# A change to a kernel

A Trainium2 kernel in Tile. Each change is traced through the code before it is run; then its result is given, and at the end why.

## The inputs

From the reference program:

~~~python
kernel_name = 'mk_adj_seq_d2_adj_256_48dfc1'
~~~

The reference program's inputs, by name, type and shape:

~~~text
x: float32 [64, 256, 256]
adj: int32 [64, 256, 256]
L0_gnn_W1: float32 [256, 256]
L0_gnn_a1: float32 [512, 1]
L0_gnn_W2: float32 [256, 256]
L0_gnn_a2: float32 [512, 1]
L0_gnn_w_ff1: float32 [256, 1024]
L0_gnn_b_ff1: float32 [1024]
L0_gnn_w_ff2: float32 [1024, 256]
L0_gnn_b_ff2: float32 [256]
L0_gnn_g_ln1: float32 [256]
L0_gnn_b_ln1: float32 [256]
L0_gnn_g_ln2: float32 [256]
L0_gnn_b_ln2: float32 [256]
L1_gnn_Wq: float32 [256, 256]
L1_gnn_bq: float32 [256]
L1_gnn_Wk: float32 [256, 256]
L1_gnn_bk: float32 [256]
L1_gnn_Wv: float32 [4, 256, 256]
L1_gnn_bv: float32 [4, 256]
L1_gnn_Wo: float32 [256, 256]
L1_gnn_bo: float32 [256]
L1_gnn_W1: float32 [256, 1024]
L1_gnn_b1: float32 [1024]
L1_gnn_W2: float32 [1024, 256]
L1_gnn_b2: float32 [256]
L1_gnn_g1: float32 [256]
L1_gnn_beta1: float32 [256]
L1_gnn_g2: float32 [256]
L1_gnn_beta2: float32 [256]
~~~

## The kernel

This version passes the check below. Parts that the changes do not touch are left out, as marked.

~~~python
import math
from contextlib import ExitStack
import concourse.bass as bass
import concourse.tile as tile
from concourse import mybir
from concourse.masks import make_identity
from concourse._compat import with_exitstack
F32 = mybir.dt.float32
I32 = mybir.dt.int32
AF = mybir.ActivationFunctionType
ALU = mybir.AluOpType
AX = mybir.AxisListType
PSUM = bass.MemoryType.PSUM
P = 128
NEG = -9000000000000000.0
ALPHA = 0.2
# ... lines 17 to 26 left out
):
    nc = tc.nc
    B, N, F = x.shape
    FF = g_wf1.shape[1]
    NR = t_Wv.shape[0]
    H = 8
    DH = F // H
    KB = F // P
    FB = FF // P
    NB = N // P
    G = 2
    T = G * NB
    TN = G * N
    HPB = P // DH
    assert F == 256 and N == 256 and TN == 512 and DH == 32
    const = ctx.enter_context(tc.tile_pool(name="gconst", bufs=1))
    io = ctx.enter_context(tc.tile_pool(name="gio", bufs=2))
    work = ctx.enter_context(tc.tile_pool(name="gwork", bufs=2))
    psum = ctx.enter_context(tc.tile_pool(name="gpsum", bufs=1, space=PSUM))
    ctx.enter_context(nc.allow_non_contiguous_dma(reason="vectors, once"))
    def bank(name):
        return psum.tile([P, 512], F32, tag="g", name=name, bufs=3)
# ... lines 49 to 80 left out
        wt = work.tile([P, KB, F], F32, tag="h1", name=f"{name}wt", bufs=1)
# ... lines 82 to 98 left out
    wf1, wf2 = weight(g_wf1, "wf1"), weight(g_wf2, "wf2")
    bf1 = column(g_bf1, "bf1")
    lg1, lb1 = column(g_g1, "lg1"), column(g_b1, "lb1")
    lg2, lb2 = column(g_g2, "lg2"), column(g_b2, "lb2")
    rg1, rb1, rg2, rb2 = row(g_g1, "rg1"), row(g_b1, "rb1"), row(g_g2, "rg2"), row(g_b2, "rb2")
    rbf2, rbo, rbt2 = row(g_bf2, "rbf2"), row(t_bo, "rbo"), row(t_b2, "rbt2")
    wq, wk, wo = weight(t_Wq, "wq"), weight(t_Wk, "wk"), weight(t_Wo, "wo")
    bq, bk = column(t_bq, "bq"), column(t_bk, "bk")
# ... lines 107 to 111 left out
    b1 = column(t_b1, "b1")
    lg3, lb3 = column(t_g1, "lg3"), column(t_be1, "lb3")
    rg3, rb3, rg4, rb4 = row(t_g1, "rg3"), row(t_be1, "rb3"), row(t_g2, "rg4"), row(t_be2, "rb4")
# ... lines 115 to 117 left out
    def to_features(src, name, scale=None, shift=None):
        dst = work.tile([P, KB, TN], F32, tag="hT", name=name, bufs=3)
        for k in range(KB):
            ps = bank(f"{name}p{k}")
            for t in range(T):
                nc.tensor.transpose(ps[:, t * P:(t + 1) * P], src[:, t, k * P:(k + 1) * P], ident)
            if scale is None:
                nc.vector.tensor_copy(dst[:, k, :], ps)
            else:
                nc.vector.tensor_scalar(dst[:, k, :], ps, scale[:, k:k + 1], shift[:, k:k + 1],
                                        op0=ALU.mult, op1=ALU.add)
        return dst
    def adjacency(u, af):
        aT, off = [], []
# ... lines 132 to 137 left out
            a = work.tile([P, NB * N], F32, tag="aT", name=f"aT{u}_{b}", bufs=4)
# ... lines 139 to 144 left out
    def gat_weighted(u, l, hT, weights, off):
        we, wa = weights
        name = f"{u}_{l}"
        rows = bank(f"rows{name}")
        for k in range(KB):
            nc.tensor.matmul(rows, wa[:, k, :], hT[:, k, :], start=(k == 0), stop=(k == KB - 1))
        wh = work.tile([P, T, F + 1], F32, tag="wh", name=f"wh{name}")
# ... lines 152 to 164 left out
        rz = work.tile([P, T], F32, tag="rz", name=f"rz{name}")
        for b in range(G):
# ... lines 167 to 171 left out
            for t in range(b * NB, (b + 1) * NB):
                nc.scalar.activation(s[:, t, :], s[:, t, :], AF.Exp, bias=nm[:, t:t + 1],
                                     accum_out=z[:, t:t + 1])
# ... lines 175 to 179 left out
    def add_blocks(u, name, y, res, b, lhs, rhs, n):
        ps = bank(f"{name}{u}_{b}")
        for i in range(NB):
            t = b * NB + i
            for k in range(n):
                nc.tensor.matmul(ps[:, i * F:(i + 1) * F], lhs(t, k), rhs(b, k),
                                 start=(k == 0), stop=(k == n - 1))
        bt = slice(b * NB, (b + 1) * NB)
        nc.vector.tensor_tensor(y[:, bt, :].rearrange("p t f -> p (t f)"), ps,
                                res[:, bt, :].rearrange("p t f -> p (t f)"), ALU.add)
    def normed(u, l, y):
        st = work.tile([P, T, 6], F32, tag="st", name=f"st{u}_{l}")
        mv = work.tile([P, T, 2], F32, tag="mv", name=f"mv{u}_{l}")
        ve = work.tile([P, T], F32, tag="ve", name=f"ve{u}_{l}")
        rs = work.tile([P, T], F32, tag="rs", name=f"rs{u}_{l}")
        for t in range(T):
            nc.vector.bn_stats(st[:, t, :], y[:, t, :])
            nc.vector.bn_aggr(mv[:, t, :], st[:, t, :])
        nc.vector.tensor_scalar(ve, mv[:, :, 1], EPS, None, op0=ALU.add)
        nc.gpsimd.tensor_tensor(rs, ve, mhalf, ALU.pow)
        for t in range(T):
            nc.vector.tensor_scalar(y[:, t, :], y[:, t, :], mv[:, t, 0:1], rs[:, t:t + 1],
                                    op0=ALU.subtract, op1=ALU.mult)
        return y
    def affine(u, l, xn, g, b):
        r = work.tile([P, T, F], F32, tag="res", name=f"res{u}_{l}")
        nc.gpsimd.tensor_mul(r, xn, g[:, None, :].to_broadcast([P, T, F]))
        nc.gpsimd.tensor_add(r, r, b[:, None, :].to_broadcast([P, T, F]))
        return r
    def feed_forward(u, l, hT, wi, bi, func, wo_, res):
        h1 = work.tile([P, FB, TN], F32, tag="h1", name=f"h1{u}_{l}", bufs=1)
# ... lines 211 to 221 left out
    def attention(u, hT, aT):
        qk = []
# ... lines 224 to 232 left out
        q, k_ = qk
# ... lines 234 to 245 left out
        def weighted(b, h):
            m, a = divmod(h, HPB)
            hp = slice(a * DH, (a + 1) * DH)
# ... lines 249 to 258 left out
            for i in range(NB):
                nc.scalar.activation(e[:, i, :], ps[:, i, :], AF.Exp, bias=nm[:, 0, i:i + 1],
                                     scale=isd, accum_out=nm[:, 1, i:i + 1])
# ... lines 262 to 264 left out
        def applied(b, h, e, po):
            m, a = divmod(h, HPB)
            hp = slice(a * DH, (a + 1) * DH)
# ... lines 268 to 295 left out
    with tc.For_i(0, B // G, 1) as at:
        u = "g"
        xs, af = load(at)
        aT, off = adjacency(u, af)
        hT = to_features(xs, f"xT{u}")
        att, whs = gat_weighted(u, 0, hT, gat1, off)
        hT = work.tile([P, KB, TN], F32, tag="hT", name=f"gT{u}", bufs=3)
# ... lines 303 to 318 left out
        hT = to_features(xn, f"h1T{u}", lg1, lb1)
# ... lines 320 to 322 left out
        hT = to_features(xn, f"h2T{u}", lg2, lb2)
# ... lines 324 to 330 left out
        hT = to_features(xn, f"h3T{u}", lg3, lb3)
# ... lines 332 to 344 left out
):
    nc = tc.nc
    B, N, F = x.shape
    FF = g_wf1.shape[1]
    H = 8
    DH = F // H
    KB = F // P
    FB = FF // P
    NB = N // P
    G = 2
    T = G * NB
    TN = G * N
    NG = B // G
    HPB = P // DH
    WX = F + 4
    WH = F + 2
    assert F == 256 and N == 256 and TN == 512 and DH == 32
    const = ctx.enter_context(tc.tile_pool(name="const", bufs=1))
    io = ctx.enter_context(tc.tile_pool(name="io", bufs=2))
    work = ctx.enter_context(tc.tile_pool(name="work", bufs=2))
    psum = ctx.enter_context(tc.tile_pool(name="psum", bufs=1, space=PSUM))
    ctx.enter_context(nc.allow_non_contiguous_dma(reason="vectors, once"))
    def bank(name):
        return psum.tile([P, 512], F32, tag="g", name=name, bufs=6)
    Q = P // 32
    def load_x(u):
        xq = io.tile([P, KB, TN], F32, tag="xq", name=f"xq{u}", bufs=1)
        xu = x[G * u:G * (u + 1)].rearrange("b (n r) (k q c) -> q k r (b n) c", r=32, k=KB, c=32)
        for q in range(Q):
            for k in range(KB):
                nc.sync.dma_start(xq[q * 32:(q + 1) * 32, k, :].rearrange("r (n c) -> r n c", c=32), xu[q, k])
        g[u].update(xq=xq)
    def load_rows(u):
        y = io.tile([P, T, F], F32, tag="y", name=f"y{u}", bufs=4)
        nc.sync.dma_start(y, x[G * u:G * (u + 1)].rearrange("b (c p) f -> p (b c) f", p=P))
        g[u].update(y=y)
    def load_adjacency(u):
        aq = io.tile([P, T, N], I32, tag="aq", name=f"aq{u}", bufs=1)
        au = adj[G * u:G * (u + 1)].rearrange("b (n r) (j q c) -> q b r j n c", r=32, j=NB, c=32)
        for q in range(Q):
            for b in range(G):
                nc.sync.dma_start(
                    aq[q * 32:(q + 1) * 32, b * NB:(b + 1) * NB, :].rearrange("r j (n c) -> r j n c", c=32),
                    au[q, b])
        g[u].update(aq=aq)
    def load_first():
        h1 = work.tile([P, FB, TN], F32, tag="h1", name="first", bufs=1)
# ... lines 392 to 405 left out
    lowg = const.tile([P, T], F32, name="lowg")
# ... lines 407 to 414 left out
    def columns(vs, name, queue, tag):
        ns = [v.shape[0] // P for v in vs]
        rows = work.tile([P, KB, TN], F32, tag=tag, name=f"{name}r", bufs=1)[:, 0, 0:P]
        t = const.tile([P, sum(ns)], F32, name=name)
        at, views = 0, []
# ... lines 420 to 423 left out
        ps = bank(f"{name}p")
# ... lines 425 to 433 left out
    def gat_weights():
        w1s = work.tile([P, KB, F], F32, tag="hT", name="gw1")
        nc.scalar.dma_start(w1s, g_W1.rearrange("(c p) f -> p c f", p=P))
        w2e = work.tile([P, KB, WX], F32, tag="wh", name="gw2e")
# ... lines 438 to 466 left out
    wf1, wf2 = weight(g_wf1, "wf1"), weight(g_wf2, "wf2")
    lg1, lb1, bf1, lg2, lb2, bq, bk, lg3, lb3, b1 = columns(
        (g_g1, g_b1, g_bf1, g_g2, g_b2, t_bq, t_bk, t_g1, t_be1, t_b1), "cols", nc.scalar, "q")
    rg1, rb1, rg2, rb2 = row(g_g1, "rg1"), row(g_b1, "rb1"), row(g_g2, "rg2"), row(g_b2, "rb2")
    wq, wk, wo = weight(t_Wq, "wq"), weight(t_Wk, "wk"), weight(t_Wo, "wo")
# ... lines 472 to 478 left out
    rg3, rb3, rg4, rb4 = row(t_g1, "rg3"), row(t_be1, "rb3"), row(t_g2, "rg4"), row(t_be2, "rb4")
    def seven(w, name):
        h = FF // 2
        a11, a12, a21, a22 = (w[:, k, o * h:(o + 1) * h] for o in range(2) for k in range(2))
        s1, s2, s4 = (const.tile([P, h], F32, name=f"{name}s{n}") for n in (1, 2, 4))
        nc.gpsimd.tensor_tensor(s1, a21, a22, ALU.add)
        nc.gpsimd.tensor_tensor(s2, s1, a11, ALU.subtract)
        nc.gpsimd.tensor_tensor(s4, a12, s2, ALU.subtract)
        nc.gpsimd.tensor_tensor(a21, a11, a21, ALU.subtract)
        return a11, a12, a22, s1, s2, a21, s4
    def seven_out(w, name):
        h = F // 2
        b11, b12, b21, b22 = (w[:, k * FB // 2:(k + 1) * FB // 2, o * h:(o + 1) * h]
                              for k in range(2) for o in range(2))
        t1, t2, t4 = (const.tile([P, FB // 2, h], F32, name=f"{name}t{n}") for n in (1, 2, 4))
        nc.gpsimd.tensor_tensor(t1, b12, b11, ALU.subtract)
        nc.gpsimd.tensor_tensor(t2, b22, t1, ALU.subtract)
        nc.gpsimd.tensor_tensor(t4, b21, t2, ALU.subtract)
        nc.gpsimd.tensor_tensor(b12, b22, b12, ALU.subtract)
        return b11, b21, b22, t1, t2, b12, t4
    def shifted(w, blocks, shift, bias, name):
        ps = bank(f"{name}sp{blocks[0]}")
        for f in blocks:
            for k in range(KB):
                nc.tensor.matmul(ps[:, f:f + 1], w[:, k, f * P:(f + 1) * P], shift[:, k:k + 1],
                                 start=(k == 0), stop=(k == KB - 1))
        fs = slice(blocks[0], blocks[-1] + 1)
        nc.vector.tensor_tensor(bias[:, fs], bias[:, fs], ps[:, fs], ALU.add)
# ... lines 507 to 519 stand in the diff
            scaled(w, lg2)
        yield
        ps = bank("rbvp")
        for k in range(KB):
            nc.tensor.matmul(ps, lb2[:, k:k + 1].to_broadcast([P, P]), wv[:, k].rearrange("p r f -> p (r f)"),
                             start=(k == 0), stop=(k == KB - 1))
        nc.vector.tensor_tensor(rbv, rbv, ps, ALU.add)
        scaled(wv.rearrange("p c r f -> p c (r f)"), lg2)
        shifted(w1, range(FB // 2), lb3, b1, "b1")
        yield
        shifted(w1, range(FB // 2, FB), lb3, b1, "b1")
        scaled(w1, lg3)
        w1s.extend(seven(w1, "w1"))
        w2s.extend(seven_out(w2, "w2"))
        yield
    fold = folding()
    rows = work.tile([P, T, 2 * F], F32, tag="v", name="rows", bufs=1)
    for n, (rb, v) in enumerate(((rb1, g_bf2), (rb2, t_bo), (rb3, t_b2))):
        nc.gpsimd.tensor_add(rb, rb, row(v, None, rows[:, n, :F]))
    mark = {}
    def behind(*names):
        stack = ExitStack()
        for n in names:
            stack.enter_context(tc.issue_after(mark[n].ins))
        return stack
    def to_features(src, name):
        dst = work.tile([P, KB, TN], F32, tag="hT", name=name)
        for k in range(KB):
            ps = bank(f"{name}p{k}")
            for t in range(T):
                nc.tensor.transpose(ps[:, t * P:(t + 1) * P], src[:, t, k * P:(k + 1) * P], ident)
            (nc.vector.tensor_copy if k else nc.scalar.copy)(dst[:, k, :], ps)
        return [dst[:, k] for k in range(KB)]
    def adjacency(u, aq):
        aT = work.tile([P, T, N], I32, tag="aT", name=f"aT{u}")
        nc.vector.transpose(aT.rearrange("p t n -> p (t n)"), aq.rearrange("p t n -> p (t n)"))
        return aT
    def normed_features(u, l, xn, natural=False, queues=(nc.sync,)):
        yt = work.tile([P, Q, KB, T, 32], F32, tag="yt", name=f"yt{u}_{l}", bufs=1)
# ... lines 559 to 563 left out
            hT = work.tile([P, KB, TN], F32, tag="hT", name=f"hT{u}_{l}")
# ... lines 565 to 570 left out
        hT = work.tile([P, Q, KB, T, 32], F32, tag="hT", name=f"hT{u}_{l}")
# ... lines 572 to 581 left out
    def early_first(z):
        d = g[z]
        d["aT"] = work.tile([P, T, N], I32, tag="aT", name=f"aT{z}")
        for b in range(G):
# ... lines 586 to 590 left out
            nc.scalar.copy(d["aT"][:, b * NB:(b + 1) * NB, :].rearrange("p t n -> p (t n)"), ps)
        d["xT"] = to_features(d["y"], f"xT{z}")
    def checked(u, aq):
        a = aq.rearrange("p t n -> p (t n)")
        nc.vector.scalar_tensor_tensor(a, a, 1.0, a, op0=ALU.subtract, op1=ALU.mult,
                                       accum_out=other[:, u:u + 1])
    def projected(u, hT, blocks, xp):
        if xp is None:
            xp = work.tile([P, T, WX], F32, tag="wh", name=f"xp{u}")
        for t in blocks:
            ps = bank(f"xpp{u}_{t}")
# ... lines 602 to 604 left out
            nc.scalar.copy(xp[:, t, :], ps[:, :WX])
        return xp
    def score_rows(u, l, wh, c):
        rows = bank(f"rows{u}_{l}")
        for t in range(T):
# ... lines 610 to 637 stand in the diff
        for t in blocks:
            b, i = divmod(t, NB)
            ps = bank(f"hpp{u}_{t}")
            for j in range(NB):
                nc.tensor.matmul(ps[:, :WH], s[:, b * NB + j, i * P:(i + 1) * P],
                                 xp[:, b * NB + j, :WH], start=(j == 0), stop=(j == NB - 1))
            nc.scalar.copy(hp[:, t, :WH], ps[:, :WH])
        return hp
    def add_blocks(u, name, y, b, lhs, rhs, n):
        ps = bank(f"{name}{u}_{b}")
        for i in range(NB):
            t = b * NB + i
            for k in range(n):
                nc.tensor.matmul(ps[:, i * F:(i + 1) * F], lhs(t, k), rhs(b, k),
                                 start=(k == 0), stop=(k == n - 1))
        yb = y[:, b * NB:(b + 1) * NB, :].rearrange("p t f -> p (t f)")
        mark["summed"] = nc.vector.tensor_tensor(yb, ps, yb, ALU.add)
    def normed(u, l, y, blocks=range(T)):
        applied_norm(y, *norm(u, l, y, blocks))
# ... lines 657 to 663 stand in the diff
        for t in blocks:
            nc.vector.bn_stats(st[:, t, :], y[:, t, :])
            nc.vector.bn_aggr(mv[:, t, :], st[:, t, :])
        nc.gpsimd.tensor_scalar(rs[:, bt], mv[:, bt, 1], EPS, 0.0, op0=ALU.add, op1=ALU.add)
        nc.gpsimd.tensor_tensor(rs[:, bt], rs[:, bt], mhalf[:, bt], ALU.pow)
        if l == 3:
            nc.gpsimd.tensor_add(high[:, bt], high[:, bt], mv[:, bt, 0])
        return blocks, mv, rs, nm
    def applied_norm(y, blocks, mv, rs, nm):
        bt = slice(blocks[0], blocks[0] + len(blocks))
        nc.vector.scalar_tensor_tensor(nm[:, bt], mv[:, bt, 0], -1.0, rs[:, bt],
                                       op0=ALU.mult, op1=ALU.mult)
        for t in blocks:
            mark["normed"] = nc.scalar.activation(y[:, t, :], y[:, t, :], AF.Identity,
                                                  bias=nm[:, t:t + 1], scale=rs[:, t:t + 1])
# ... lines 679 to 685 stand in the diff
            return tt[:, n * N:(n + 1) * N].rearrange("p (t a r) -> p t a r", t=NB, r=32)
        def sub(n, x_, y_):
            nc.vector.tensor_tensor(moving(n), x_, y_, ALU.subtract)
        sub(0, quarter[0][1], quarter[0][0])
        sub(1, quarter[1][1], moving(0))
        sub(2, quarter[1][1], quarter[0][1])
        sub(3, quarter[1][0], moving(1))
        halves = range(2)
# ... lines 694 to 700 stand in the diff
                nc.tensor.matmul(ps[:, i * N:(i + 1) * N], w_[:, f * P:(f + 1) * P], m,
                                 start=first and i == 0, stop=True,
                                 skip_group_check=True)
        def pair(ps):
            return ps.rearrange("p (f n) -> p f n", f=2)
        def copied(h, o, b, ps):
            mark["copied"] = nc.scalar.copy(out(h, o, b), pair(ps))
        def added(h, o, b):
            mark["added"] = nc.vector.tensor_tensor(out(h, o, b), pair(one[h]), out(h, o, b), ALU.add)
# ... lines 710 to 716 stand in the diff
            n, h = name[0], "ab".index(name[1])
            if n == "2":
                two[h] = bank(f"h1b{u}_{l}_{h}")
                product(two[h], h, a12, quarter[1][0], True)
                copied(h, 0, 0, two[h])
            elif n == "1":
                one[h] = bank(f"h1a{u}_{l}_{h}")
                product(one[h], h, a11, quarter[0][0], True)
                added(h, 0, 0)
            elif n == "5":
                product(two[h], h, s1, moving(0), True)
                copied(h, 1, 1, two[h])
                mark["fifth"] = mark["copied"]
            elif n == "3":
                product(two[h], h, s4, quarter[1][1], False)
                copied(h, 0, 1, two[h])
            elif n == "6":
                product(one[h], h, s2, moving(1), False)
# ... lines 735 to 741 stand in the diff
            elif n == "s":
                done(h, 1, 1)
            else:
                product(one[h], h, a22, moving(3), False)
                done(h, 1, 0, one[h])
        def steps(names):
# ... lines 748 to 822 stand in the diff
        wvf = wv.rearrange("p c r f -> p c (r f)")
        for t in blocks:
            ps = bank(f"vp{u}_{t}")
            for k in range(KB):
                nc.tensor.matmul(ps, hT[k][:, t * P:(t + 1) * P], wvf[:, k, :],
                                 start=(k == 0), stop=(k == KB - 1))
            nc.vector.tensor_tensor(v[:, t, :], ps, rbv, ALU.add)
        return v
    isd = 1.0 / math.sqrt(DH)
    def weighted(u, b, m, q, k_, aT):
        n = f"{u}_{b}_{m}"
        ps = [bank(f"sp{n}_{a}") for a in range(HPB)]
        for j in range(NB):
            j0 = b * N + j * P
            for a in range(HPB):
                hp = slice(a * DH, (a + 1) * DH)
                nc.tensor.matmul(ps[a][:, j * N:(j + 1) * N], k_[hp, m, j0:j0 + P],
                                 q[hp, m, b * N:(b + 1) * N], start=True, stop=True)
        e = work.tile([P, HPB, NB * N], F32, tag="e", name=f"e{n}")
        ea = work.tile([P, HPB, NB * N], F32, tag="ea", name=f"ea{n}")
        ab = aT[:, b * NB:(b + 1) * NB, :].rearrange("p t n -> p (t n)")
        for a in range(HPB):
            mark[f"exp{b * KB + m}"] = nc.scalar.activation(e[:, a, :], ps[a], AF.Exp, scale=isd)
        return b, m, ab, e, ea
    def masked(b, m, ab, e, ea, pairs=(0, 2)):
        for a in pairs:
            nc.vector.tensor_tensor(ea[:, a:a + 2, :], e[:, a:a + 2, :],
                                    ab[:, None, :].to_broadcast([P, 2, NB * N]), ALU.mult)
    def node_sums(b, m, ab, e, ea):
        es = work.tile([P, HPB, N], F32, tag="es", name=f"es_{b}_{m}")
        mark[f"summed{b * KB + m}"] = nc.vector.tensor_add(es, e[:, :, 0:N], e[:, :, N:2 * N])
        return e, ea, es
    def applied(b, m, v, e, ea, es, po, zo):
        terms = [(j, v[:, b * NB + j, r * F + m * P:r * F + (m + 1) * P], w)
                 for r, w in ((0, e), (1, ea)) for j in range(NB)]
        for n, (j, vs, w) in enumerate(terms):
            for a in range(HPB):
                hp = slice(a * DH, (a + 1) * DH)
                nc.tensor.matmul(po[hp, m * N:(m + 1) * N], vs[:, hp], w[:, a, j * N:(j + 1) * N],
                                 start=(n == 0), stop=(n == len(terms) - 1))
        for a in range(HPB):
# ... lines 864 to 870 stand in the diff
        nc.gpsimd.tensor_add(low, low, rq)
        nc.vector.transpose(rz.rearrange("p (n r) -> p n r", r=32),
                            rq[:, :, None].to_broadcast([P, KB * N // 32, 32]))
        mark[f"divided{b}"] = nc.vector.tensor_tensor(
            oT[:, :, b * N:(b + 1) * N], po.rearrange("p (m n) -> p m n", m=KB),
            rz.rearrange("p (m n) -> p m n", m=KB), ALU.mult)
    def early(z):
        d = g[z]
        xT = work.tile([P, KB, TN], F32, tag="hT", name=f"xT{z}")
        nc.vector.transpose(xT.rearrange("p k n -> p (k n)"), d["xq"].rearrange("p k n -> p (k n)"))
        d["xT"] = [xT[:, k] for k in range(KB)]
    def early_adjacency(z):
        g[z]["aT"] = adjacency(z, g[z]["aq"])
# ... lines 884 to 931 stand in the diff
        affine(y[:, bt, :], rg4, rb4)
        b = slice(G * u + bt.start // NB, G * u + bt.stop // NB)
        nc.sync.dma_start(out[b].rearrange("b (c p) f -> p (b c) f", p=P), y[:, bt, :])
    def finish(u, y, b):
        normed(u, 3, y, range(b * NB, (b + 1) * NB))
        stored(u, y, slice(b * NB, (b + 1) * NB))
    def first_hidden(x_):
        X = g[x_]
        hT = X["hT"]
        if x_ == 0:
# ... lines 942 to 957 stand in the diff
        def scores(n):
            e[n] = weighted(y_, *quads[n], q, k_, Y["aT"])
        def masks(n, *pairs):
            masked(*e[n], *pairs)
        def totals(n):
            e[n] = node_sums(*e[n])
        def sums(n):
            b, m = quads[n]
            if m == 0:
                acc[b] = [psum.tile([P, 512], F32, tag=t_, name=f"{t_}{y_}_{b}") for t_ in ("po", "zo")]
# ... lines 968 to 974 stand in the diff
        def first(names, ends=0):
            if X:
                steps(names)
# ... lines 978 to 988 stand in the diff
            steps = first_hidden(x_) if X else None
            scores(1)
            if Z:
                early(z)
            masks(1)
            totals(1)
            piece()
            sums(0)
            first("2a 1a 5a", 1)
            scores(2)
            sums(1)
            shares(0)
            first("3a 6a", 1)
            masks(2, (0,))
            first("2b 1b")
            masks(2, (2,))
            first("5b 7a 3b ra 6b")
            totals(2)
            first("4a 7b")
            scores(3)
# ... lines 1009 to 1109 stand in the diff
        affine(g[0]["y"], rg1, rb1)
        load_x(2)
# ... lines 1112 to 1120 stand in the diff
        for u in range(NG):
            turn(u, u + 1, u + 2)
    c = work.tile([P, 4], F32, tag="mv", name="checks")
    for n, v in enumerate((low, lowg, high, other)):
        nc.vector.tensor_reduce(c[:, n:n + 1], v, AX.X, ALU.add)
    s = work.tile([P, 1], F32, tag="ve", name="checked")
    nc.vector.tensor_reduce(s, c[:, 0:3], AX.X, ALU.add)
# ... lines 1128 to 1130 left out
    nc.vector.tensor_tensor(good[:, 0:1], good[:, 0:1], good[:, 1:2], ALU.mult)
    ps = bank("goodp")
    nc.tensor.matmul(ps[:1, :1], good[:, 0:1], ones[:, 0:1], start=True, stop=True)
    nc.vector.tensor_scalar(bad, ps[:1, :1], -1.0, float(P), op0=ALU.mult, op1=ALU.add)
# ... lines 1135 to 1150 left out
def kernel(**inputs):
# ... lines 1152 to 1156 left out
    for name in _INS:
        a = _np.ascontiguousarray(inputs[name])
        arrays[f"in_{name}_dram"] = a
        args.append(nc.dram_tensor(f"in_{name}_dram", a.shape, mybir.dt.from_np(a.dtype), kind="ExternalInput").ap())
    shape = inputs["x"].shape
    args.append(nc.dram_tensor("out_0_dram", shape, F32, kind="ExternalOutput").ap())
# ... lines 1163 to 1166 left out
~~~

## The check

Each version is built for the chip and then run in the instruction-level simulator with its race detector on. The run must end, and the outputs must be finite and agree with the reference within bounds. A version can fail by a data race, a semaphore race, a deadlock, NaN or inf, wrong values, a read of memory that it has not written, or a refusal by the build. The simulator fills memory that was never written with NaN and refuses most reads of bytes that still belong to an earlier tile. Tile gives a tile its slot at its first write; tiles of one tag take their slots in the order in which the code first writes them, while other ready work may be reordered; a deadlock over slots is found when the kernel is built.

## Change 1, to the kernel above

~~~diff
--- before.py
+++ after.py
@@ -507,13 +507,14 @@
     def scaled(w, scale):
         for k in range(KB):
             nc.gpsimd.tensor_scalar(w[:, k], w[:, k], scale[:, k:k + 1], 1.0, op0=ALU.mult, op1=ALU.mult)
-    wf1s, w1s, w2s = [], [], []
+    wf1s, wf2s, w1s, w2s = [], [], [], []
     def folding():
         shifted(wf1, range(FB // 2), lb1, bf1, "bf1")
         yield
         shifted(wf1, range(FB // 2, FB), lb1, bf1, "bf1")
         scaled(wf1, lg1)
         wf1s.extend(seven(wf1, "wf1"))
+        wf2s.extend(seven_out(wf2, "wf2"))
         yield
         for w, bias, name in ((wq, bq, "bq"), (wk, bk, "bk")):
             shifted(w, range(KB), lb2, bias, name)
@@ -610,28 +611,37 @@
             nc.tensor.transpose(rows[:, t * P:(t + 1) * P],
                                 wh[:, t, c:c + 1].to_broadcast([P, P]), ident)
         return rows
-    def gat_softmax(u, l, wh, rows, c, aT):
-        name = f"{u}_{l}"
-        s = (work.tile([P, T, N], F32, tag="s", name=f"s{name}", bufs=1) if u > 1 else
-             work.tile([P, 2 * T, N], F32, tag="e", name=f"s{name}")[:, :T])
-        z = work.tile([P, T], F32, tag="z", name=f"z{name}")
-        for b in range(G):
+    class Softmax:
+        def __init__(s, u, l, wh, rows, c):
+            s.u, s.wh, s.rows, s.c = u, wh, rows, c
+            s.s = (work.tile([P, T, N], F32, tag="s", name=f"s{u}_{l}", bufs=1) if u > 1 else
+                   work.tile([P, 2 * T, N], F32, tag="e", name=f"s{u}_{l}")[:, :T])
+            s.z = work.tile([P, T], F32, tag="z", name=f"z{u}_{l}")
+        def block(s, b):
+            return s.s[:, b * NB:(b + 1) * NB, :].rearrange("p t n -> p (t n)")
+        def scores(s, b):
             for t in range(b * NB, (b + 1) * NB):
-                nc.scalar.activation(s[:, t, :], rows[:, b * N:(b + 1) * N], AF.Identity,
-                                     bias=wh[:, t, c:c + 1])
-            sb = s[:, b * NB:(b + 1) * NB, :].rearrange("p t n -> p (t n)")
-            nc.vector.scalar_tensor_tensor(sb, sb, ALPHA, sb, op0=ALU.mult, op1=ALU.max)
-            nc.scalar.activation(sb, sb, AF.Exp)
+                nc.scalar.activation(s.s[:, t, :], s.rows[:, b * N:(b + 1) * N], AF.Identity,
+                                     bias=s.wh[:, t, s.c:s.c + 1])
+            nc.vector.scalar_tensor_tensor(s.block(b), s.block(b), ALPHA, s.block(b), op0=ALU.mult, op1=ALU.max)
+        def exp(s, b):
+            nc.scalar.activation(s.block(b), s.block(b), AF.Exp)
+        def masks(s, b):
             for t in range(b * NB, (b + 1) * NB):
-                nc.vector.scalar_tensor_tensor(s[:, t, :], s[:, t, :], 1.0, aT[:, t, :],
-                                               op0=ALU.mult, op1=ALU.mult,
-                                               accum_out=z[:, t:t + 1])
-        nc.vector.reciprocal(z, z)
-        nc.gpsimd.tensor_add(lowg, lowg, z)
-        return s, z
-    def scaled_rows(wh, z, w):
-        for t in range(T):
-            mark["scaled"] = nc.scalar.activation(wh[:, t, :w], wh[:, t, :w], AF.Copy, scale=z[:, t:t + 1])
+                nc.vector.scalar_tensor_tensor(s.s[:, t, :], s.s[:, t, :], 1.0, g[s.u]["aT"][:, t, :],
+                                               op0=ALU.mult, op1=ALU.mult, accum_out=s.z[:, t:t + 1])
+        def shares(s):
+            nc.vector.reciprocal(s.z, s.z)
+            nc.gpsimd.tensor_add(lowg, lowg, s.z)
+        def all(s):
+            for b in range(G):
+                s.scores(b)
+                s.exp(b)
+                s.masks(b)
+            s.shares()
+        def scaled(s, w):
+            for t in range(T):
+                nc.scalar.activation(s.wh[:, t, :w], s.wh[:, t, :w], AF.Copy, scale=s.z[:, t:t + 1])
     def gat_first(u, s, xp, hp=None, blocks=range(T)):
         if hp is None:
             hp = work.tile([P, T, WX], F32, tag="wh", name=f"hp{u}")
@@ -657,7 +667,7 @@
     def norm(u, l, y, blocks=range(T)):
         n, t0 = f"{u}_{l}_{blocks[0]}", blocks[0]
         bt = slice(t0, t0 + len(blocks))
-        st = work.tile([P, T, 6], F32, tag="st", name=f"st{n}")
+        st = work.tile([P, T, 6], F32, tag="st", name=f"st{n}", bufs=1)
         mv = work.tile([P, T, 2], F32, tag="mv", name=f"mv{n}")
         rs = work.tile([P, T], F32, tag="rs", name=f"rs{n}")
         nm = work.tile([P, T], F32, tag="nm", name=f"nm{n}")
@@ -679,7 +689,7 @@
     def affine(y, g_, b_):
         nc.vector.tensor_mul(y, y, g_[:, None, :].to_broadcast(list(y.shape)))
         nc.vector.tensor_add(y, y, b_[:, None, :].to_broadcast(list(y.shape)))
-    def hidden_seven(u, l, hT, w, bi, func, h1, tt):
+    def hidden_seven(u, l, hT, w, bi, func, d, tt):
         a11, a12, a22, s1, s2, s3, s4 = w
         quarter = [[hT[k][:, b * NB:(b + 1) * NB] for b in range(G)] for k in range(KB)]
         def moving(n):
@@ -694,7 +704,7 @@
         one, two = ([None, None] for _ in halves)
         def out(h, o, b):
             f = o * FB // 2 + 2 * h
-            return h1[:, f:f + 2, b * N:(b + 1) * N]
+            return d["h1"][:, f:f + 2, b * N:(b + 1) * N]
         def product(ps, h, w_, m, first):
             for i in range(2):
                 f = 2 * h + i
@@ -710,7 +720,7 @@
         def done(h, o, b, ps=None):
             for i in range(2):
                 f = o * FB // 2 + 2 * h + i
-                y = h1[:, f, b * N:(b + 1) * N]
+                y = d["h1"][:, f, b * N:(b + 1) * N]
                 nc.scalar.activation(y, y if ps is None else ps[:, i * N:(i + 1) * N], func,
                                      bias=bi[:, f:f + 1])
         def step(name):
@@ -735,7 +745,7 @@
                 added(h, 0, 1)
             elif n == "r":
                 for f in range(2 * h, 2 * h + 2):
-                    nc.scalar.activation(h1[:, f, :], h1[:, f, :], func, bias=bi[:, f:f + 1])
+                    nc.scalar.activation(d["h1"][:, f, :], d["h1"][:, f, :], func, bias=bi[:, f:f + 1])
             elif n == "7":
                 product(one[h], h, s3, moving(2), False)
                 added(h, 1, 1)
@@ -748,75 +758,55 @@
             for name in names.split():
                 step(name)
         return steps
-    def hidden_out_block(u, l, y, h1, wo_, t):
-        b, i = divmod(t, NB)
-        if i == 0:
-            hidden_ps[u, l] = bank(f"yfp{l}_{u}_{b}")
-        ps = hidden_ps[u, l]
-        for k in range(FB):
-            nc.tensor.matmul(ps[:, i * F:(i + 1) * F], h1[:, k, t * P:(t + 1) * P], wo_[:, k, :],
-                             start=(k == 0), stop=(k == FB - 1))
-        if i == NB - 1:
-            yb = y[:, b * NB:(b + 1) * NB, :].rearrange("p t f -> p (t f)")
-            nc.vector.tensor_tensor(yb, ps, yb, ALU.add)
-    def hidden_out_seven(u, l, y, h1, w, s1, s2, s3, s4):
-        b11, b21, b22, t1, t2, t3, t4 = w
-        K2, F2 = FB // 2, F // 2
-        a11, a12, a21, a22 = (h1[:, k * K2:(k + 1) * K2, b * N:(b + 1) * N]
-                              for b in range(2) for k in range(2))
-        nc.vector.tensor_tensor(s1, a21, a22, ALU.add)
-        nc.vector.tensor_tensor(s2, s1, a11, ALU.subtract)
-        nc.vector.tensor_tensor(s4, a12, s2, ALU.subtract)
-        mark["quarters"] = nc.vector.tensor_tensor(s3, a11, a21, ALU.subtract)
-        def product(ps, a, w_, first):
+    class HiddenOut:
+        def __init__(s, u, l, y, h1, w, sums):
+            K2 = FB // 2
+            s.n, s.y, s.w, s.s = f"{l}_{u}", y, w, sums
+            s.a = [h1[:, k * K2:(k + 1) * K2, b * N:(b + 1) * N] for b in range(2) for k in range(2)]
+            s.ps = {}
+        def sums(s, *which):
+            a11, a12, a21, a22 = s.a
+            s1, s2, s3, s4 = s.s
+            for n in which:
+                o, x_, y_, op = ((s1, a21, a22, ALU.add), (s2, s1, a11, ALU.subtract),
+                                 (s3, a11, a21, ALU.subtract), (s4, a12, s2, ALU.subtract))[n - 1]
+                mark["quarters"] = nc.vector.tensor_tensor(o, x_, y_, op)
+        def product(s, n):
+            b11, b21, b22, t1, t2, t3, t4 = s.w
+            K2, F2 = FB // 2, F // 2
+            if n in (1, 2, 5):
+                s.ps[n] = bank(f"yf{n}_{s.n}")
+            for old, new in ((1, 6), (6, 7), (7, 4), (5, 3)):
+                if n == new:
+                    s.ps[n] = s.ps[old]
+            a, w_ = {1: (s.a[0], b11), 2: (s.a[1], b21), 5: (s.s[0], t1), 6: (s.s[1], t2),
+                     3: (s.s[3], b22), 7: (s.s[2], t3), 4: (s.a[3], t4)}[n]
             for i in range(NB):
                 for k in range(K2):
-                    nc.tensor.matmul(ps[:, i * F2:(i + 1) * F2], a[:, k, i * P:(i + 1) * P], w_[:, k, :],
-                                     start=first and i == 0 and k == 0, stop=True, skip_group_check=True)
-        def added(b, o, ps):
-            yq = y[:, b * NB:(b + 1) * NB, o * F2:(o + 1) * F2]
-            nc.vector.tensor_tensor(yq, ps[:, :F].rearrange("p (i f) -> p i f", i=NB), yq, ALU.add)
-        n = f"{l}_{u}"
-        one = bank(f"yf1{n}")
-        product(one, a11, b11, True)
-        added(0, 0, one)
-        yield
-        two = bank(f"yf3{n}")
-        product(two, s1, t1, True)
-        added(1, 1, two)
-        yield
-        ps = bank(f"yf2{n}")
-        product(ps, a12, b21, True)
-        added(0, 0, ps)
-        yield
-        product(one, s2, t2, False)
-        added(0, 1, one)
-        yield
-        product(two, s4, b22, False)
-        added(0, 1, two)
-        yield
-        product(one, s3, t3, False)
-        added(1, 1, one)
-        yield
-        product(one, a22, t4, False)
-        added(1, 0, one)
-        yield
-    hidden_ps = {}
-    def hidden_out(u, l, y, h1, wo_):
-        for t in range(T):
-            hidden_out_block(u, l, y, h1, wo_, t)
-    def queries_keys(u, hT):
-        qk = []
-        for w, c, name in ((wq, bq, "q"), (wk, bk, "k")):
-            d = work.tile([P, KB, TN], F32, tag=name, name=f"{name}{u}", bufs=1)
-            for m in range(KB):
-                ps = bank(f"{name}p{u}_{m}")
-                for k in range(KB):
-                    nc.tensor.matmul(ps, w[:, k, m * P:(m + 1) * P], hT[k],
-                                     start=(k == 0), stop=(k == KB - 1))
-                nc.scalar.activation(d[:, m, :], ps, AF.Identity, bias=c[:, m:m + 1])
-            qk.append(d)
-        return qk
+                    nc.tensor.matmul(s.ps[n][:, i * F2:(i + 1) * F2], a[:, k, i * P:(i + 1) * P], w_[:, k, :],
+                                     start=n in (1, 2, 5) and i == 0 and k == 0, stop=True,
+                                     skip_group_check=True)
+        def add(s, n):
+            b, o = {1: (0, 0), 2: (0, 0), 5: (1, 1), 6: (0, 1), 3: (0, 1), 7: (1, 1), 4: (1, 0)}[n]
+            F2 = F // 2
+            yq = s.y[:, b * NB:(b + 1) * NB, o * F2:(o + 1) * F2]
+            nc.vector.tensor_tensor(yq, s.ps[n][:, :F].rearrange("p (i f) -> p i f", i=NB), yq, ALU.add)
+        def __call__(s, *which):
+            for n in which:
+                s.product(n)
+                s.add(n)
+    def out_sums(u, l):
+        return [work.tile([P, HPB, NB * N], F32, tag=t, name=f"{t}q{u}_{l}")[:, :, i * N:(i + 1) * N]
+                for t in ("e", "ea") for i in range(2)]
+    def projection(u, hT, name, w, c):
+        d = work.tile([P, KB, TN], F32, tag=name, name=f"{name}{u}", bufs=1)
+        def step(m):
+            ps = bank(f"{name}p{u}_{m}")
+            for k in range(KB):
+                nc.tensor.matmul(ps, w[:, k, m * P:(m + 1) * P], hT[k],
+                                 start=(k == 0), stop=(k == KB - 1))
+            nc.scalar.activation(d[:, m, :], ps, AF.Identity, bias=c[:, m:m + 1])
+        return d, step
     def values(u, hT, blocks, v=None):
         if v is None:
             v = work.tile([P, T, 2 * F], F32, tag="v", name=f"v{u}", bufs=1)
@@ -864,7 +854,7 @@
             nc.tensor.matmul(zo[a * DH:(a + 1) * DH, m * N:(m + 1) * N], ones, es[:, a, :],
                              start=True, stop=True)
     def divided(u, b, po, zo, oT):
-        rz = work.tile([P, KB * N], F32, tag="rz", name=f"rz{u}_{b}", bufs=1)
+        rz = work.tile([P, KB * N], F32, tag="s" if u < NG - 1 else "yt", name=f"rz{u}_{b}", bufs=1)
         rq = work.tile([P, KB * N // 32], F32, tag="rq", name=f"rq{u}_{b}")
         nc.vector.transpose(rz, zo)
         nc.vector.reciprocal(rq, rz.rearrange("p (n r) -> p n r", r=32)[:, :, 0])
@@ -884,48 +874,42 @@
     def project(z, blocks=range(T)):
         d = g[z]
         d["xp"] = projected(z, d["xT"], blocks, d.get("xp"))
-    def first_rows(z):
-        g[z]["rows"] = score_rows(z, 0, g[z]["xp"], F + 2)
+    def first_scores(z):
+        d = g[z]
+        d["m"] = Softmax(z, 0, d["xp"], score_rows(z, 0, d["xp"], F + 2), F + 3)
+    def second_scores(z):
+        d = g[z]
+        d["m"] = Softmax(z, 1, d["hp"], score_rows(z, 1, d["hp"], F), F + 1)
     def first_softmax(z):
+        first_scores(z)
+        g[z]["m"].all()
+        g[z]["m"].scaled(WH)
+    def second_softmax(z):
+        second_scores(z)
+        g[z]["m"].all()
+        g[z]["m"].scaled(F)
+    def first_sums(z, blocks=range(T)):
         d = g[z]
-        d["s"], d["z"] = gat_softmax(z, 0, d["xp"], d["rows"], F + 3, d["aT"])
-    def first_scaled(z):
-        scaled_rows(g[z]["xp"], g[z]["z"], WH)
-    def first_scores(z):
-        first_rows(z)
-        first_softmax(z)
-        first_scaled(z)
-    def second_rows(z):
-        g[z]["rows"] = score_rows(z, 1, g[z]["hp"], F)
-    def second_softmax(z):
+        d["hp"] = gat_first(z, d["m"].s, d["xp"], None if blocks[0] == 0 else d["hp"], blocks)
+    def second_sums(z):
         d = g[z]
-        d["s"], d["z"] = gat_softmax(z, 1, d["hp"], d["rows"], F + 1, d["aT"])
-        scaled_rows(d["hp"], d["z"], F)
-    def second_scores(z):
-        second_rows(z)
-        second_softmax(z)
-    def second_sums(x_, on_tensor=False):
-        d = g[x_]
-        s, hp, y = d["s"], d["hp"], d["y"]
         for b in range(G):
-            add_blocks(x_, "ygp", y, b,
-                       lambda t, k: s[:, t // NB * NB + k, t % NB * P:(t % NB + 1) * P],
-                       lambda b, k: hp[:, b * NB + k, :F], NB)
-        normed(x_, 0, y)
-        if on_tensor:
-            next(fold)
-        d["hT"] = to_features(y, f"h1T{x_}") if on_tensor else normed_features(x_, 0, y)
+            add_blocks(z, "ygp", d["y"], b,
+                       lambda t, k: d["m"].s[:, t // NB * NB + k, t % NB * P:(t % NB + 1) * P],
+                       lambda b, k: d["hp"][:, b * NB + k, :F], NB)
     left = []
-    def out_pieces(u, y, h1, last):
+    def out_pieces(u, y, h1):
         if u == NG - 2:
             s = [work.tile([P, T, N], F32, tag="s", name=f"sq{u}", bufs=1),
                  work.tile([P, T, WX], F32, tag="wh", name=f"wq{u}")[:, :, :N]]
             s += [io.tile([P, T, N], F32, tag=t, name=f"sq{u}_{t}", bufs=1) for t in ("xq", "aq")]
         else:
-            s = [work.tile([P, HPB, NB * N], F32, tag=t, name=f"{t}q{u}")[:, :, i * N:(i + 1) * N]
-                 for t in ("e", "ea") for i in range(2)]
-        for n, _ in enumerate(hidden_out_seven(u, 1, y, h1, w2s, *s)):
-            if last and n in (4, 6):
+            s = out_sums(u, 1)
+        end = HiddenOut(u, 1, y, h1, w2s, s)
+        end.sums(1, 2, 4, 3)
+        for n, p in enumerate((1, 5, 2, 6, 3, 7, 4)):
+            end(p)
+            if n in (4, 6):
                 finish(u, y, n // 6)
             yield
     def stored(u, y, bt):
@@ -942,16 +926,17 @@
             hT = [h.rearrange("p (t a r) -> p t a r", t=T, r=32) for h in hT]
         X["h1"] = work.tile([P, FB, TN], F32, tag="h1", name=f"h1{x_}_0", bufs=1)
         tt = work.tile([P, Q, KB, T, 32], F32, tag="yt", name=f"tt{x_}_0", bufs=1)
-        return hidden_seven(x_, 0, hT, wf1s, bf1, AF.Relu, X["h1"],
+        return hidden_seven(x_, 0, hT, wf1s, bf1, AF.Relu, X,
                             tt.rearrange("p q k t r -> p (q k t r)"))
     def piece():
         if left:
             next(left[0], None)
     def turn(y_, x_, z):
         Y, X, Z = (g.get(u) for u in (y_, x_, z))
-        hT = Y["hT"]
-        q, k_ = queries_keys(y_, hT)
+        hT, y = Y["hT"], Y["y"]
         quads = [(b, m) for b in range(G) for m in range(KB)]
+        q, query = projection(y_, hT, "q", wq, bq)
+        k_, key = projection(y_, hT, "k", wk, bk)
         oT = q
         acc = [None] * G
         e = {}
@@ -968,7 +953,6 @@
             applied(b, m, v, *e.pop(n), *acc[b])
         def shares(b):
             divided(y_, b, *acc[b], oT)
-        y = Y["y"]
         def out_(b):
             add_blocks(y_, "yop", y, b, lambda t, k: oT[:, k, t * P:(t + 1) * P],
                        lambda b, k: wo[:, k, :], KB)
@@ -978,11 +962,21 @@
             else:
                 for _ in range(ends):
                     piece()
-        scores(0)
-        if z + 1 < NG:
-            load_x(z + 1)
-        with tc.manual_schedule(engines={getattr(mybir.EngineType, n) for n in
-                                         ("PE", "SP", "DVE", "Activation")[:4 if X else 2]}):
+        order = tc.manual_schedule(engines={getattr(mybir.EngineType, n) for n in
+                                            ("PE", "SP", "DVE", "Activation")[:2]})
+        with order:
+            query(0)
+            query(1)
+            if X:
+                applied_norm(X["y"], *X.pop("n"))
+            key(0)
+            key(1)
+            if X:
+                X["hT"] = normed_features(x_, 0, X["y"])
+                affine(X["y"], rg1, rb1)
+            scores(0)
+            if z + 1 < NG:
+                load_x(z + 1)
             masks(0)
             totals(0)
             v = values(y_, hT, range(T))
@@ -1009,101 +1003,146 @@
             first("sa rb sb", 2)
             masks(3)
             totals(3)
-            sums(2)
-            last = norm(waiting[0][0], 3, waiting[0][1]) if waiting else None
             if Z:
                 project(z, range(0, T // 2))
             first("4b")
+            sums(2)
             sums(3)
+            last = norm(waiting[0][0], 3, waiting[0][1]) if waiting else None
             shares(1)
             out_(0)
             piece()
             if Z:
                 project(z, range(T // 2, T))
+            if X:
+                out = HiddenOut(x_, 0, X["y"], X["h1"], wf2s, out_sums(x_, 0))
+                out.sums(1, 2)
             out_(1)
             if Z:
-                first_rows(z)
+                first_scores(z)
             if waiting:
                 applied_norm(waiting[0][1], *last)
-            normed(y_, 2, y)
+            n = norm(y_, 2, y)
+            if X:
+                out.product(1)
+                out.sums(4, 3)
+            applied_norm(y, *n)
             if Z:
                 early_adjacency(z)
-        if X:
-            hT = normed_features(y_, 2, y, queues=(nc.sync, nc.scalar))
-        if Z:
-            with behind("transposed", "placed"):
-                first_softmax(z)
-        if X:
-            affine(X["y"], rg1, rb1)
-        else:
-            piece()
-            hT = to_features(y, f"h3T{y_}")
-            hT = [h.rearrange("p (t a r) -> p t a r", t=T, r=32) for h in hT]
-        affine(y, rg3, rb3)
-        if X:
-            hidden_out(x_, 0, X["y"], X["h1"], wf2)
-        h1 = work.tile([P, FB, TN], F32, tag="h1", name=f"h1{y_}_1", bufs=1)
-        tt = work.tile([P, HPB, NB * N], F32, tag="e", name=f"tt{y_}_1")
-        second = hidden_seven(y_, 1, hT, w1s, b1, AF.Gelu, h1, tt.rearrange("p a n -> p (a n)"))
-        second("2a 1a 2b 1b 5a 5b")
-        if Z:
-            with behind("copied"):
-                first_scaled(z)
-        second("3a 3b 6a ra 6b rb")
-        if Z:
-            Z["hp"] = gat_first(z, Z["s"], Z["xp"], None, range(0, T // 2))
-        second("7a sa 7b sb")
-        if Z:
-            gat_first(z, Z["s"], Z["xp"], Z["hp"], range(T // 2, T))
-        second("4a 4b")
-        if X:
-            with behind("fifth"):
-                normed(x_, 1, X["y"])
-            X["hT"] = (normed_features(x_, 1, X["y"], natural=True) if Z
-                       else to_features(X["y"], f"h2T{x_}"))
-        if Z:
+            if X:
+                out.product(2)
+                hT = normed_features(y_, 2, y, queues=(nc.sync, nc.scalar))
+                out.add(1)
+                out.add(2)
+            else:
+                piece()
+                hT = to_features(y, f"h3T{y_}")
+                hT = [h.rearrange("p (t a r) -> p t a r", t=T, r=32) for h in hT]
+                affine(y, rg3, rb3)
+            if X:
+                out(5)
+            if Z:
+                Z["m"].scores(0)
+            if X:
+                out(6)
+            if Z:
+                Z["m"].scores(1)
+                Z["m"].exp(0)
+                Z["m"].exp(1)
+            if X:
+                out(3)
+            tt = work.tile([P, HPB, NB * N], F32, tag="e", name=f"tt{y_}_1")
+            second = hidden_seven(y_, 1, hT, w1s, b1, AF.Gelu, Y, tt.rearrange("p a n -> p (a n)"))
+            if X:
+                out(7)
+            if Z:
+                Z["m"].masks(0)
+            if X:
+                out(4)
+            h1 = Y["h1"] = work.tile([P, FB, TN], F32, tag="h1", name=f"h1{y_}_1", bufs=1)
+            second("2a 1a")
+            if Z:
+                Z["m"].masks(1)
+                Z["m"].shares()
+            second("2b 1b")
+            if X:
+                n = norm(x_, 1, X["y"])
+            second("5a 5b")
+            if Z:
+                Z["m"].scaled(WH)
+            second("3a 3b 6a 6b")
+            if waiting:
+                stored(*waiting.pop(), slice(0, T))
+            if z + 1 < NG:
+                load_rows(z + 1)
+            if X:
+                applied_norm(X["y"], *n)
+            if Z:
+                first_sums(z, range(0, T // 2))
+            second("ra rb 7a 7b")
+            if Z:
+                X["hT"] = normed_features(x_, 1, X["y"], natural=True)
+                first_sums(z, range(T // 2, T))
+            if X:
+                affine(y, rg3, rb3)
+            second("sa sb 4a 4b")
+            if X and not Z:
+                X["hT"] = to_features(X["y"], f"h2T{x_}")
+            if y_ >= NG - 2:
+                pieces = out_pieces(y_, y, h1)
+                if X:
+                    left.append(pieces)
+                    affine(X["y"], rg2, rb2)
+                else:
+                    for _ in pieces:
+                        pass
+                return
+            second_scores(z)
+            out = HiddenOut(y_, 1, y, h1, w2s, out_sums(y_, 1))
+            out.product(1)
+            out.sums(1, 2)
+            Z["m"].scores(0)
+            out.add(1)
+            out.product(2)
+            Z["m"].scores(1)
+            Z["m"].exp(0)
+            Z["m"].exp(1)
+            out.sums(4, 3)
+            out.add(2)
+            out(5)
+            Z["m"].masks(0)
+            out(6)
+            Z["m"].masks(1)
+            Z["m"].shares()
+            Z["m"].scaled(F)
+            out(3)
+            affine(X["y"], rg2, rb2)
+            out(7)
             checked(z, Z["aq"])
-        if z + 1 < NG:
-            load_adjacency(z + 1)
-        if waiting:
-            with behind("added"):
-                stored(*waiting.pop(), slice(0, T))
-        if z + 1 < NG:
-            load_rows(z + 1)
-        if Z:
-            second_rows(z)
-        pieces = out_pieces(y_, y, h1, y_ >= NG - 2)
-        if y_ == NG - 2:
-            left.append(pieces)
-            affine(X["y"], rg2, rb2)
-            return
-        for n, _ in enumerate(pieces):
-            if Z and n == 2:
-                second_softmax(z)
-            if Z and n == 5:
-                second_sums(z)
-        if not X:
-            return
-        with behind("summed", "quarters"):
-            affine(X["y"], rg2, rb2)
-        waiting.append((y_, y))
+            if z + 1 < NG:
+                load_adjacency(z + 1)
+            second_sums(z)
+            Z["n"] = norm(z, 0, Z["y"])
+            out(4)
+            waiting.append((y_, y))
     waiting = []
-    def first_sums(z):
-        g[z]["hp"] = gat_first(z, g[z]["s"], g[z]["xp"])
     with tc.manual_schedule(engines={mybir.EngineType.PE, mybir.EngineType.SP}):
-        for stage in (early_first, project, first_scores):
+        for stage in (early_first, project, first_softmax):
             stage(0)
         early_first(1)
         next(fold)
-        for stage in (project, first_scores):
+        for stage in (project, first_softmax):
             stage(1)
         first_sums(0)
         next(fold)
-        second_scores(0)
+        second_softmax(0)
         first_sums(1)
         next(fold)
-        second_scores(1)
-        second_sums(0, on_tensor=True)
+        second_softmax(1)
+        second_sums(0)
+        normed(0, 0, g[0]["y"])
+        next(fold)
+        g[0]["hT"] = to_features(g[0]["y"], "h1T0")
         with behind("summed"):
             for u in range(2):
                 checked(u, g[u]["aq"])
@@ -1112,9 +1151,12 @@
         load_rows(2)
         load_adjacency(2)
         first_hidden(0)("2a 1a 2b 1b 5a 5b 3a 3b 6a ra 6b rb 7a sa 7b sb 4a 4b")
-        hidden_out(0, 0, g[0]["y"], g[0]["h1"], wf2)
+        first = HiddenOut(0, 0, g[0]["y"], g[0]["h1"], wf2s, out_sums(0, 0))
+        first.sums(1, 2, 4, 3)
+        first(1, 2, 5, 6, 3, 7, 4)
         normed(0, 1, g[0]["y"])
         second_sums(1)
+        g[1]["n"] = norm(1, 0, g[1]["y"])
         g[0]["hT"] = to_features(g[0]["y"], "h2T0")
         affine(g[0]["y"], rg2, rb2)
         next(fold)
~~~

### Trace

1. The hunks.
- `folding`: adds `seven_out(wf2, "wf2")`, with three const tiles [P, FB//2, 128], and overwrites the `b12` view of `wf2`.
- `gat_softmax` and `scaled_rows` become `Softmax`: tags "s", "e", "z"; `aT` is read late through `g[s.u]`.
- `st` gets `bufs=1`.
- `hidden_seven` reads `d["h1"]` late.
- `HiddenOut`, `out_sums` (tags "e", "ea") and `projection` (tags "q", "k") replace the older helpers.
- `rz` moves to tag "s" for u < NG-1, otherwise "yt".
- The first normalisation leaves `second_sums`.
- `turn` is reordered as a whole under `manual_schedule` on PE and SP.
- The prologue uses `HiddenOut` for graph 0 and stores `g[1]["n"]`.

2. Names in the prologue. The four `next(fold)` calls now stand explicitly before "h1T0", as the fourth did inside `second_sums`. `wf2s` is filled in the second, before `HiddenOut(0, 0, ...)`. The old readers of `wf2` (`hidden_out`) are all removed, so the overwritten `b12` is read only as `t3`. `X.pop("n")` finds `g[1]["n"]` in turn 0, and `Z["n"]` of the turn before afterwards. `Z["aT"]` is set by `early_adjacency(z)` before `Z["m"].masks(0)`. `Y["h1"]` is set before `second("2a 1a")`, while the four `sub` lines touch only `hT` and `tt`. `affine(X["y"], rg1, rb1)` follows `normed_features` and precedes the adds of `out`. No name is read unset.

3. Arithmetic of `HiddenOut`. Bank 1 holds P1, then P1+P6, then +P7, then +P4; bank 5 holds P5, then +P3. The adds give C11 = P1+P2, C12 = (P1+P6)+(P5+P3), C22 = P5+(P1+P6+P7), and C21 = P1+P6+P7+P4 with `t4 = b21 - t2`. These are the sums of the removed generator. `start` is set only for `i == 0 and k == 0` of a fresh bank, so block i=1 overwrites on cleared bits, and products 6, 7, 4, 3 accumulate. `add(1)` precedes `product(6)` in each of the four uses. The values close.

4. PSUM tag "g", 6 slots. In the first `out`: the `rows` bank (until `scores(1)`), ps1, ps2 (freed by `add(2)`) and ps5 make 4. ps1 ends at `out(4)`, before the four banks of `second`, and `first_sums` uses the two spare ones. At the end: `rows`, ps1, ps2, ps5, then two "ygp" banks after rows, ps2 and ps5 are read out. The peak is 6.

5. Small tags. "mv", "rs", "nm" have 2 slots. At the end of turn u, `Z["n"]` holds one "mv" slot until `applied_norm(X["y"], *X.pop("n"))` opens the next turn. Then `last` and `norm(y_, 2, y)` follow, and `applied_norm(..., *last)` comes before the second of them. At most 2 are live. `st` is read by `bn_aggr` inside the same `norm`, so one slot suffices. Tag "s": `rz` of `shares(0)` and `shares(1)` is finished inside `divided`, before `scores(0)` of the Softmax writes its tile. `sq` is written after both `rz` tiles of turn NG-2, and turn NG-1 puts `rz` on "yt". The sizes are 4096 bytes against 2048, and the tag takes the maximum. These close.

6. Tag "h1", 1 slot. The last reader of `X["h1"]` is `product(4)`, and the next tile is first written at `second("2a ...")`, after `out(4)`. This order is sound.

7. Tag "e", pool `work` with `bufs=2`. In a turn with X, `out_sums(x_, 0)` takes one slot A (s1, s2), and an "ea" slot (s3, s4). The four attention tiles are finished by `sums(3)`. `tt` is first written by `sub(0..3)` after `out(3)` and takes slot B. A ends with `product(6)`; `tt` ends with step "4b". `out_sums(y_, 1)` is written after that. Two slots are enough. In turn NG-1, the `left` sums use "s", "wh", "xq", "aq", so "e" is free for attention.

8. Tag "hT", `work.tile([P, KB, TN], F32, tag="hT", ...)` with 2 slots. Do the live tiles in the first half of a turn fit? Turn 0, which has X = g[1] and Z = g[2], in code order:
- T1 = `Y["hT"]` ("h2T0"), read by `query`, `key` and by `values(y_, hT, range(T))`.
- T2 = `X["hT"] = normed_features(x_, 0, X["y"])`, whose printed line allocates `tag="hT"`. It is read by `sub` in `first_hidden` and by the products 2, 1 and 3: `quarter[1][0]`, `quarter[0][0]`, `quarter[1][1]`.
- T3 = `xT` in `early(z)`, written after `values`, read by both `project` calls.
T3 takes the slot of T1, whose last reader `values` precedes `early(z)`. Two are live at a time.

9. Second half. T4 = `normed_features(y_, 2, y, ...)` comes after "4b" and both `project` calls, so both slots are free. T5 = `normed_features(x_, 1, ..., natural=True)` is written after "ra rb 7a 7b", and T4's last direct reader is "3b". T5 lives into the next turn as T1. In turn NG-2, `to_features(..., "h2T")` follows the same pattern. "hT" closes.

10. Tag "yt", 1 slot. At the turn's start `normed_features(x_, 0)` writes `yt`, and its readers lie in left-out lines of that function. `tt{x_}_0` is written later by `first_hidden` and ends at "4b", before `normed_features(y_, 2)`. In turn NG-1 there is no X, so only `rz` uses the tag. The order holds on the printed lines.

11. Tags "wh", "y", "aq", "z". "wh": `xp` then `hp`; `hp` ends at `second_sums(z)` in the same turn. In turn NG-1 `wq` finds a free slot. "y", 4 slots: waiting, Y, X, Z are live, and `load_rows(z + 1)` directly follows `stored(*waiting.pop(), ...)`. SP order: the store comes before the load that needs its slot. `load_adjacency(z + 1)` follows `checked`, and `load_x(z + 1)` waits on `early(z)`'s input from the earlier turn. Here a question remains: `load_x(z + 1)` stands before `early(z)` in code, with "xq" at `bufs=1`, and is inside the SP manual order. SP blocks on that load until `early(z)` reads `xq{z}`. `early(z)` needs T1's slot, freed by `values`, which needs `Y["hT"]` and nothing from SP behind the load. T2's DMAs precede `load_x` on SP, so they are issued. `early(z)` runs on VectorE and needs nothing from SP behind the load. The chain ends without a cycle.

12. SBUF. The new const tiles take 3 × (FB//2) × 128 × 4 bytes. With FB//2 = 4, which `HPB` = 4 in the `out_sums` shape implies, that is 6144 bytes. Freed: tag "rz" 2048 bytes and one "st" slot of 96 bytes, perhaps padded. Net growth is about 4 KiB per partition. Most allocations are left out, so the total cannot be formed; the trimming of `st` suggests a total near the limit.

13. Weighing. No printed line gives a certain fault. The riskiest access is `load_x(z + 1)` held in SP order on the one "xq" slot, closed because `early(z)` needs nothing from SP behind the load. Next is the 4 KiB growth, a possible refusal for space that cannot be summed. The forecast is a pass, with space and a slot deadlock as the open risks.

Verdict before the run: it passes the check (chance of passing: 62 in 100).

### Result

The version deadlocked.

~~~text
DeadlockException: Deadlock detected!
Tile aT2_1178 (needed by I-1179, InstStreamTranspose from kernel.py::556) is waiting for a slot of tag 'aT' of pool 'work' (bufs=2); all of that tag's slots are held by aT0_203, aT1_271.
Tile eq0_0_622 (needed by I-626, InstTensorTensor from kernel.py::773) is waiting for a slot of tag 'e' of pool 'work' (bufs=2); all of that tag's slots are held by eq0_0_621, s1_1_455.
If the tiles on a line above must be live at the same time, raise bufs= for their tag or give some of them another tag.
  line 1205, in kernel: with tile.TileContext(nc) as tc:
~~~

## Trying a fix

The second line of the message is the root. The comprehension in `out_sums` calls `work.tile` once for each `i`, so it makes two "e" and two "ea" tiles, where step 7 counted one slot A. In the prologue `sums(1, 2, 4, 3)` writes s1 into eq0_0_621, while s1_1_455, the Softmax tile of graph 1, holds the other of 2 slots. Tile eq0_0_622 then waits. s1_1 is freed by `second_sums(1)`, whose matmuls stand in the manual PE order behind `first(1, 2, 5, 6, 3, 7, 4)`; product 6 needs eq0_0_622. aT2_1178 on the first line waits only because the attention of turn 0, which would free aT0_203, is never reached. The prologue's new `HiddenOut` use set this off. A repair must hold both halves in one tile per tag; more slots would cost space.

~~~diff
--- before.py
+++ after.py
@@ -797,6 +797,6 @@
                 s.add(n)
     def out_sums(u, l):
-        return [work.tile([P, HPB, NB * N], F32, tag=t, name=f"{t}q{u}_{l}")[:, :, i * N:(i + 1) * N]
-                for t in ("e", "ea") for i in range(2)]
+        both = [work.tile([P, HPB, NB * N], F32, tag=t, name=f"{t}q{u}_{l}") for t in ("e", "ea")]
+        return [w[:, :, i * N:(i + 1) * N] for w in both for i in range(2)]
     def projection(u, hT, name, w, c):
         d = work.tile([P, KB, TN], F32, tag=name, name=f"{name}{u}", bufs=1)
~~~

The prologue now needs one "e" slot beside s1_1, so all seven products can run and `second_sums(1)` follows. Each view covers its own half of a tile, so no values change and no space is added. In a turn the sums take one slot and `tt` the other; the sums end at product 6 and `tt` at "4b". The aT wait should clear once turn 0 runs. A later slot cycle or the unsummed SBUF total could still show, which keeps the odds moderate. Chance of passing: 73 in 100.

The patched version passed the check.

The run confirms that one tile per tag breaks the slot cycle and that no other fault stops the check; the patched version was not run on a chip. The patch cures the fault and keeps the whole change. It gives up only the separate release of s1 and s2, and of s3 and s4. Writing `second_sums(1)` ahead of the sums in the prologue is another place to mend, untested, so the "must" in the try is too strong. The message names no "ea" tile, so nothing printed shows that the merge on that tag was needed.

## Why change 1 failed

The deciding rule is in the kernel's own `bufs=2` for `work`: a third live tile of a tag waits for a release, and under `manual_schedule` that release may not depend on PE work that stands behind the waiter's own reader.

Before the change the prologue took no sums tiles at all, since `hidden_out(0, 0, ...)` read `h1` directly. `out_pieces` carried the same comprehension, but only in turns, where the `Softmax` tile of a graph with `u > 1` lies on tag "s".

On a chip. The build stops while the instructions are being ordered, so no program exists and nothing reaches a chip.

The trace in hindsight. Step 7 read the slices `[:, :, i * N:(i + 1) * N]` as two views of one tile. Its "Two slots are enough" rested on that miscount, though for tag "e" within a turn the conclusion still held: `s1` and `s2` would fill both slots and end at `product(5)` and `product(6)`, before `tt` is first written.

No step counted tag "e" in the prologue. Step 2 visited `HiddenOut(0, 0, ...)` for names only, and the `u > 1` condition, which puts the `Softmax` tiles of graphs 0 and 1 on "e", was not followed up.

Step 13 found no certain fault on the printed lines, though these lines suffice to show one. Its two open risks, `load_x(z + 1)` ahead of `early(z)` and the `seven_out(wf2, "wf2")` tiles, both remain in the patched version, which passed.

To carry over. When a helper that allocates tagged tiles gets a new call site, count the `tile()` calls it really executes (a call inside a two-level comprehension runs once per pair), and add the tiles of that tag whose last reader comes later in a manually ordered queue. A sum above `bufs` is a deadlock only where none of the tiles that then hold the slots can be released without work that itself waits for the new tile. Do this for the prologue as well as for the steady turn.
